# A change to a kernel

A Trainium2 kernel in raw Bass. Each change is traced through the code before it is run; then its result is given, and at the end why.

## The inputs

From the reference program:

~~~python
kernel_name = 'mk_dlrm_tower_d1_rec_r8_325c94'
~~~

The reference program's inputs, by name, type and shape:

~~~text
dense_ctx: float32 [2048, 16]
ids: int32 [2048, 40]
tbl_0: float32 [12500, 64]
tbl_1: float32 [1250, 64]
tbl_2: float32 [1250, 64]
tbl_3: float32 [125000, 64]
tbl_4: float32 [1250, 64]
tbl_5: float32 [12500, 64]
tbl_6: float32 [125000, 64]
tbl_7: float32 [1000, 64]
tbl_8: float32 [1000, 64]
tbl_9: float32 [125000, 64]
tbl_10: float32 [12500, 64]
tbl_11: float32 [1250, 64]
tbl_12: float32 [12500, 64]
tbl_13: float32 [1250, 64]
tbl_14: float32 [1000, 64]
tbl_15: float32 [1250, 64]
tbl_16: float32 [1250, 64]
tbl_17: float32 [1250, 64]
tbl_18: float32 [1250, 64]
tbl_19: float32 [1250, 64]
tbl_20: float32 [1000, 64]
tbl_21: float32 [1000, 64]
tbl_22: float32 [1250, 64]
tbl_23: float32 [1000, 64]
tbl_24: float32 [1250, 64]
tbl_25: float32 [12500, 64]
tbl_26: float32 [12500, 64]
tbl_27: float32 [1250, 64]
tbl_28: float32 [1250, 64]
tbl_29: float32 [12500, 64]
tbl_30: float32 [1250, 64]
tbl_31: float32 [1000, 64]
tbl_32: float32 [1000, 64]
tbl_33: float32 [1000, 64]
tbl_34: float32 [1000, 64]
tbl_35: float32 [1250, 64]
tbl_36: float32 [1250, 64]
tbl_37: float32 [1000, 64]
tbl_38: float32 [1000, 64]
tbl_39: float32 [1250, 64]
W_top1: float32 [796, 512]
b_top1: float32 [512]
W_top2: float32 [512, 256]
b_top2: float32 [256]
W_top3: float32 [256, 1]
L0_rec_W: float32 [780, 64, 64]
~~~

## The kernel

This version passes the check below.

~~~python
import concourse.bass as bass
import concourse.mybir as mybir
import numpy as np
from contextlib import ExitStack
B, F, D, DENSE = 2048, 40, 64, 16
N1, N2 = 512, 256
P128 = 128
GROUPS = 4
GB = B // GROUPS
TILES = GB // P128
PAIRS = F // 2
def unit_list():
    out = []
    for k in reversed(range(PAIRS)):
        out += [(k, jp) for jp in range(PAIRS - 1, k, -1)]
        if k % 2 == 0:
            out.append((k, k))
    return out
UNITS = unit_list()
NU = len(UNITS)
QUADS = NU // 2
ZT = 7
FIRST_QUADS = QUADS - 32 * (ZT // 2)
DENSE_ROW = 16
W_COLS = 2 * D
W_UNITS, W_SLOTS = 10, 3
W_LOADS = NU // W_UNITS
START = {}
for _n, (_k, _jp) in enumerate(UNITS):
    START.setdefault(_k, _n)
START[PAIRS - 1] = 0
def z_part(q):
    return (0, q) if q < FIRST_QUADS else (1 + (q - FIRST_QUADS) // 32, (q - FIRST_QUADS) % 32)
def part_end(p):
    return FIRST_QUADS + 32 * p
def z_place(block, half):
    part, at = z_part(block // 4)
    if part == 0:
        return 32 * (block % 4) + 2 * at + half, 0
    return 32 * (block % 4) + at, 2 * part - 1 + half
def unit_pairs(n):
    k, jp = UNITS[n]
    if k == jp:
        return [(0, 1, 2 * k, 2 * k + 1, False), (1, 0, 2 * k + 2, 2 * k + 3, True)]
    return [(b, h, 2 * k + b, 2 * jp + h, False) for b in range(2) for h in range(2)]
def z_slot(g, t):
    return ZT if t == 0 and g % 2 else t
U_SLOTS, P_SLOTS, STAGE_SLOTS = 3, 12, 6
BATCH = 2
PACE = 6.4
RAMP_UNITS, UNITS_PER_PAIR, PAIR_LEAD = 112, 10, 18
MLP_STEPS = N1 // P128 + N2 // P128 + 1
TOTAL = GROUPS * NU
def tr_at(m):
    g, r = divmod(m, PAIRS)
    if g == 0:
        first = START[PAIRS - 1 - r]
        return first - 0.5 + 0.01 * r if r < 9 else min(first - 4.5, PACE * m - 16)
    return RAMP_UNITS + UNITS_PER_PAIR * (m - PAIRS) + PAIR_LEAD + 0.3
def gather_after(m, i):
    if m < PAIRS:
        return 0
    return RAMP_UNITS + UNITS_PER_PAIR * (m - PAIRS) + i * UNITS_PER_PAIR // (2 * TILES)
def red_at(q):
    batch = 2 * q // BATCH
    return min((batch + 3) * BATCH - 0.5 + 0.0001 * (q % BATCH), TOTAL - 0.4 + 0.0001 * q)
def mlp_at(g, m):
    at = red_at((g + 1) * QUADS - 1)
    if g == GROUPS - 1:
        return at + 0.01 * (m + 1)
    return at + (m + 1) * BATCH + 0.1 + (BATCH if m >= 4 else 0) + (BATCH if m == 6 else 0)
def pe_order():
    steps = [(tr_at(m), ("tr", *divmod(m, PAIRS))) for m in range(GROUPS * PAIRS)]
    steps += [(n, ("main", *divmod(n, NU))) for n in range(TOTAL)]
    steps += [(red_at(q), ("red", *divmod(q, QUADS))) for q in range(GROUPS * QUADS)]
    steps += [(mlp_at(g, m), ("mlp", g, m)) for g in range(GROUPS) for m in range(MLP_STEPS)]
    return [s for _, s in sorted(steps, key=lambda x: x[0])]
PE_STEPS = pe_order()
U_USES = [s for s in PE_STEPS if s[0] != "red"]
U_AT = {s: k for k, s in enumerate(U_USES)}
ZP = 1 + ZT // 2
def act_order():
    steps = [(tr_at(m) + 0.001, ("v", *divmod(m, PAIRS))) for m in range(GROUPS * PAIRS)]
    steps += [(red_at(g * QUADS + part_end(p) - 1) + 0.001, ("z", g, p)) for g in range(GROUPS) for p in range(ZP)]
    steps += [(mlp_at(g, m) + 0.001, ("mlp", g, m)) for g in range(GROUPS) for m in range(MLP_STEPS)]
    return [s for _, s in sorted(steps, key=lambda x: x[0])]
def build(nc, ids, tables, dense_t, w_units, w1, b1, w2, b2, w3, y):
    fp32, i32 = mybir.dt.float32, mybir.dt.int32
    ALU = mybir.AluOpType
    ACT = mybir.ActivationFunctionType
    ctx = ExitStack()
    with ctx:
        def sb(name, shape, dt=fp32):
            return ctx.enter_context(nc.sbuf_tensor(name, shape, dt))
        def sem(name):
            return ctx.enter_context(nc.semaphore(name))
        V = sb("V", [P128, 2, PAIRS, GB])
        wf = sb("wf", [P128, W_SLOTS, W_UNITS * W_COLS])
        P = sb("P", [P128, P_SLOTS, 2, GB])
        z = sb("z", [P128, ZT + 1, GB])
        w1s = sb("w1s", [P128, ZT, N1])
        w2s = sb("w2s", [P128, N1 // P128, N2])
        w3s = sb("w3s", [P128, N2 // P128])
        b1s = sb("b1s", [P128, N1 // P128])
        b2s = sb("b2s", [P128, N2 // P128])
        h1 = sb("h1", [P128, N1 // P128, GB])
        h2 = sb("h2", [P128, N2 // P128, GB])
        ys = sb("ys", [P128, GB])
        stage = sb("stage", [P128, STAGE_SLOTS, TILES, P128])
        idx = sb("idx", [P128, GROUPS * TILES, F], i32)
        ident = sb("ident", [P128, P128])
        sel = sb("sel", [P128, 62])
        half = sb("half", [P128, 63])
        Ups = ctx.enter_context(nc.psum_tensor("Ups", [P128, U_SLOTS, 2, GB], fp32))
        Zps = ctx.enter_context(nc.psum_tensor("Zps", [P128, 2, GB], fp32))
        idx_loaded = sem("idx_loaded")
        consts_loaded = sem("consts_loaded")
        ident_zeroed = sem("ident_zeroed")
        ident_ready = sem("ident_ready")
        sel_zeroed = sem("sel_zeroed")
        sel_ready = sem("sel_ready")
        gathered = [sem(f"gathered{n}") for n in range(STAGE_SLOTS)]
        wf_loaded = [sem(f"wf_loaded{n}") for n in range(W_SLOTS)]
        dense_loaded = sem("dense_loaded")
        tr_done = sem("tr_done")
        main_done = sem("main_done")
        red_done = sem("red_done")
        mlp_done = sem("mlp_done")
        mul_done = sem("mul_done")
        v_done = sem("v_done")
        z_done = sem("z_done")
        mlp_out = sem("mlp_out")
        y_written = sem("y_written")
        block = ctx.enter_context(nc.Block())
        def wait(eng, s, value):
            if value > 0:
                eng.wait_ge(s, value)
        @block.sync
        def _(sp):
            sp.dma_start(idx[:, :, :], ids).then_inc(idx_loaded, 16)
            for c in range(GROUPS * W_LOADS):
                if c == W_SLOTS:
                    for dst, src in (
                        (w1s[:, :, :], w1),
                        (w2s[:, :, :], w2.rearrange("(k p) n -> p k n", p=P128)),
                        (w3s[:, :], w3),
                        (b1s[:, :], b1),
                        (b2s[:, :], b2),
                    ):
                        sp.dma_start(dst, src).then_inc(consts_loaded, 16)
                wait(sp, main_done, (c - W_SLOTS + 1) * W_UNITS)
                x = c % W_LOADS
                sp.dma_start(wf[:, c % W_SLOTS, :], w_units[:, x * W_UNITS * W_COLS:(x + 1) * W_UNITS * W_COLS]
                             ).then_inc(wf_loaded[c % W_SLOTS], 16)
            sp.wait_ge(y_written, 16 * GROUPS)
        @block.gpsimd
        def _(pool):
            pool.memset(ident[:, :], 0.0).then_inc(ident_zeroed, 1)
            pool.wait_ge(ident_zeroed, 1)
            pool.affine_select(out=ident[:, :], in_=ident[:, :], compare_op=ALU.not_equal, fill=1.0, base=0,
                               pattern=[[-1, P128]], channel_multiplier=1).then_inc(ident_ready, 1)
            pool.wait_ge(idx_loaded, 16)
            for m in range(GROUPS * PAIRS):
                g, r = divmod(m, PAIRS)
                wait(pool, tr_done, m - STAGE_SLOTS + 1)
                for t in range(TILES):
                    for f in range(2):
                        wait(pool, mul_done, gather_after(m, 2 * t + f))
                        field = 2 * (PAIRS - 1 - r) + f
                        pool.indirect_dma_start(
                            out=stage[:, m % STAGE_SLOTS, t, D * f:D * f + D], out_offset=None, in_=tables[field][:, :],
                            in_offset=bass.IndirectOffsetOnAxis(ap=idx[:, g * TILES + t, field:field + 1], axis=0),
                        ).then_inc(gathered[m % STAGE_SLOTS], 16)
        @block.scalar
        def _(act):
            for kind, g, x in act_order():
                if kind == "v":
                    m = g * PAIRS + x
                    slot = U_AT[("tr", g, x)] % U_SLOTS
                    act.wait_ge(tr_done, m + 1)
                    wait(act, mul_done, (g - 1) * NU)
                    act.copy(V[:, g % 2, PAIRS - 1 - x, :], Ups[:, slot, 0, :]).then_inc(v_done, 1)
                elif kind == "z":
                    act.wait_ge(red_done, g * QUADS + part_end(x))
                    if g and x:
                        act.wait_ge(mlp_done, (g - 1) * MLP_STEPS + 4)
                    if g > 1 and not x:
                        act.wait_ge(mlp_done, (g - 2) * MLP_STEPS + 4)
                    if x:
                        act.copy(z[:, 2 * x - 1:2 * x + 1, :], Zps[:, :, :]).then_inc(z_done, 1)
                    else:
                        act.copy(z[:, z_slot(g, 0), :], Zps[:, 0, :]).then_inc(z_done, 1)
                        act.wait_ge(z_done, g * ZP + 1)
                        act.dma_start(z[DENSE_ROW:DENSE_ROW + DENSE, z_slot(g, 0), :],
                                      dense_t[:, g * GB:(g + 1) * GB]).then_inc(dense_loaded, 16)
                else:
                    slot = U_AT[("mlp", g, x)] % U_SLOTS
                    if g == 0 and x == 0:
                        act.wait_ge(consts_loaded, 16 * 5)
                    act.wait_ge(mlp_done, g * MLP_STEPS + x + 1)
                    if x < 4:
                        act.activation(h1[:, x, :], Ups[:, slot, 0, :], ACT.Relu, bias=b1s[:, x:x + 1]
                                       ).then_inc(mlp_out, 1)
                    elif x < 6:
                        act.activation(h2[:, x - 4, :], Ups[:, slot, 0, :], ACT.Relu, bias=b2s[:, x - 4:x - 3]
                                       ).then_inc(mlp_out, 1)
                    else:
                        wait(act, y_written, 16 * g)
                        act.copy(ys[0:1, :], Ups[0:1, slot, 0, :]).then_inc(mlp_out, 1)
                        act.wait_ge(mlp_out, (g + 1) * MLP_STEPS)
                        act.dma_start(y[g * GB:(g + 1) * GB, :].rearrange("n o -> o n"), ys[0:1, :]
                                      ).then_inc(y_written, 16)
        @block.vector
        def _(dve):
            dve.memset(sel[:, :], 0.0).then_inc(sel_zeroed, 1)
            dve.wait_ge(sel_zeroed, 1)
            dve.memset(sel[0:D, 30:31], 1.0).then_inc(sel_ready, 1)
            dve.memset(sel[D:P128, 31:32], 1.0).then_inc(sel_ready, 1)
            dve.memset(half[:, :], 0.0).then_inc(sel_zeroed, 1)
            dve.wait_ge(sel_zeroed, 2)
            dve.memset(half[:, 31:32], 1.0).then_inc(sel_ready, 1)
            for n in range(TOTAL):
                g, x = divmod(n, NU)
                k, jp = UNITS[x]
                slot = U_AT[("main", g, x)] % U_SLOTS
                if k == jp:
                    v = V[:, g % 2, k:k + 2, :]
                else:
                    v = V[:, g % 2, jp:jp + 1, :].to_broadcast([P128, 2, GB])
                dve.wait_ge(main_done, n + 1)
                wait(dve, red_done, (n - P_SLOTS) // 2 + 1)
                dve.tensor_tensor(P[:, n % P_SLOTS, :, :], Ups[:, slot, :, :], v, ALU.mult).then_inc(mul_done, 1)
        @block.tensor
        def _(pe):
            pe.wait_ge(ident_ready, 1)
            pe.wait_ge(sel_ready, 3)
            def wait_slot(step):
                k = U_AT[step] - U_SLOTS
                if k < 0:
                    return
                kind, g, x = U_USES[k]
                if kind == "main":
                    pe.wait_ge(mul_done, g * NU + x + 1)
                elif kind == "tr":
                    pe.wait_ge(v_done, g * PAIRS + x + 1)
                else:
                    pe.wait_ge(mlp_out, g * MLP_STEPS + x + 1)
            for step in PE_STEPS:
                kind, g, x = step
                if kind != "red":
                    wait_slot(step)
                    slot = U_AT[step] % U_SLOTS
                if kind == "tr":
                    m = g * PAIRS + x
                    pe.wait_ge(gathered[m % STAGE_SLOTS], 16 * 2 * TILES * (m // STAGE_SLOTS + 1))
                    for t in range(TILES):
                        last = pe.transpose(Ups[:, slot, 0, P128 * t:P128 * (t + 1)], stage[:, m % STAGE_SLOTS, t, :],
                                            ident[:, :])
                    last.then_inc(tr_done, 1)
                elif kind == "main":
                    n = g * NU + x
                    k, jp = UNITS[x]
                    c, u = divmod(n, W_UNITS)
                    if u == 0:
                        pe.wait_ge(wf_loaded[c % W_SLOTS], 16 * (c // W_SLOTS + 1))
                    pe.wait_ge(v_done, g * PAIRS + PAIRS - k)
                    for strip in range(4):
                        for b in range(2):
                            rows, out = slice(D * b, D * b + D), slice(32 * strip, 32 * strip + 32)
                            pair = k + 1 if b and k == jp else k
                            at = u * W_COLS + 32 * strip
                            last = pe.matmul(Ups[out, slot, b, :], wf[rows, c % W_SLOTS, at:at + 32],
                                             V[rows, g % 2, pair, :], start=True, stop=True)
                    last.then_inc(main_done, 1)
                elif kind == "red":
                    part, at = z_part(x)
                    pe.wait_ge(mul_done, g * NU + 2 * x + 2)
                    if at == 0:
                        wait(pe, z_done, g * ZP + part)
                    for strip in range(4):
                        n = g * NU + 2 * x + strip // 2
                        out = slice(32 * strip, 32 * strip + 32)
                        start, stop = at == 0, x + 1 == part_end(part)
                        if part == 0:
                            last = pe.matmul(Zps[out, 0, :], sel[:, 30 - 2 * at:62 - 2 * at],
                                             P[:, n % P_SLOTS, strip % 2, :], start=start, stop=stop)
                            continue
                        for h in range(2):
                            rows = slice(D * h, D * h + D)
                            last = pe.matmul(Zps[out, h, :], half[rows, 31 - at:63 - at],
                                             P[rows, n % P_SLOTS, strip % 2, :], start=start, stop=stop)
                    last.then_inc(red_done, 1)
                elif x < 4:
                    if x == 0:
                        pe.wait_ge(consts_loaded, 16 * 5)
                        pe.wait_ge(dense_loaded, 16 * (g + 1))
                    for k in range(ZT):
                        if x == 0 and k in (0, ZT - 2):
                            pe.wait_ge(z_done, g * ZP + (ZP if k else ZP - 1))
                        last = pe.matmul(Ups[:, slot, 0, :], w1s[:, k, P128 * x:P128 * (x + 1)], z[:, z_slot(g, k), :],
                                         start=k == 0, stop=k == ZT - 1)
                    last.then_inc(mlp_done, 1)
                elif x < 6:
                    for k in range(4):
                        if x == 4:
                            pe.wait_ge(mlp_out, g * MLP_STEPS + k + 1)
                        last = pe.matmul(Ups[:, slot, 0, :], w2s[:, k, P128 * (x - 4):P128 * (x - 3)], h1[:, k, :],
                                         start=k == 0, stop=k == 3)
                    last.then_inc(mlp_done, 1)
                else:
                    for k in range(2):
                        pe.wait_ge(mlp_out, g * MLP_STEPS + 5 + k)
                        last = pe.matmul(Ups[0:1, slot, 0, :], w3s[:, k:k + 1], h2[:, k, :], start=k == 0, stop=k == 1)
                    last.then_inc(mlp_done, 1)
def kernel(**inputs):
    import concourse.bacc as bacc
    from concourse.bass_utils import run_bass_kernel_spmd
    W = np.asarray(inputs["L0_rec_W"])
    W1 = np.asarray(inputs["W_top1"])
    first = {}
    for i in range(F):
        first[i] = sum(F - 1 - a for a in range(i))
    wu = np.zeros((2, D, NU, 2, D), W.dtype)
    w1 = np.zeros((P128, ZT, N1), W1.dtype)
    for n in range(NU):
        for block, half, i, j, turned in unit_pairs(n):
            pair = first[i] + j - i - 1
            wu[block, :, n, half, :] = W[pair].T if turned else W[pair]
            row, tile = z_place(2 * n + block, half)
            w1[row, tile] = W1[pair]
    pairs = F * (F - 1) // 2
    w1[DENSE_ROW:DENSE_ROW + DENSE, 0] = W1[pairs:]
    arrays = {
        "ids": np.ascontiguousarray(np.asarray(inputs["ids"]).reshape(B // P128, P128, F).transpose(1, 0, 2)),
        "dense_t": np.ascontiguousarray(np.asarray(inputs["dense_ctx"]).T),
        "w_units": wu.reshape(P128, NU * W_COLS),
        "w1": w1,
        "b1": np.ascontiguousarray(np.asarray(inputs["b_top1"]).reshape(-1, P128).T),
        "w2": np.ascontiguousarray(inputs["W_top2"]),
        "b2": np.ascontiguousarray(np.asarray(inputs["b_top2"]).reshape(-1, P128).T),
        "w3": np.ascontiguousarray(np.asarray(inputs["W_top3"]).reshape(-1, P128).T),
    }
    for f in range(F):
        arrays[f"tbl_{f}"] = np.ascontiguousarray(inputs[f"tbl_{f}"])
    nc = bacc.Bacc("TRN2", target_bir_lowering=False, num_devices=1)
    t = {k: nc.dram_tensor(k, a.shape, mybir.dt.from_np(a.dtype), kind="ExternalInput").ap()
         for k, a in arrays.items()}
    y = nc.dram_tensor("y", [B, 1], mybir.dt.float32, kind="ExternalOutput").ap()
    build(nc, t["ids"], [t[f"tbl_{f}"] for f in range(F)], t["dense_t"], t["w_units"], t["w1"], t["b1"],
          t["w2"], t["b2"], t["w3"], y)
    r = run_bass_kernel_spmd(nc, [arrays], core_ids=[0])
    return r.results[0]["y"]
~~~

## The check

Each version is built for the chip and then run in the instruction-level simulator with its race detector on. The run must end, and the outputs must be finite and agree with the reference within bounds. A version can fail by a data race, a semaphore race, a deadlock, NaN or inf, wrong values, a read of memory that it has not written, or a refusal by the build. The simulator fills memory that was never written with NaN and refuses most reads of bytes that still belong to an earlier tile.

## Change 1, to the kernel above

~~~diff
--- before.py
+++ after.py
@@ -47,20 +47,20 @@
     return ZT if t == 0 and g % 2 else t
 U_SLOTS, P_SLOTS, STAGE_SLOTS = 3, 12, 6
 BATCH = 2
-PACE = 6.4
-RAMP_UNITS, UNITS_PER_PAIR, PAIR_LEAD = 112, 10, 18
+RAMP_UNITS, UNITS_PER_PAIR, PAIR_LEAD = 130, 10, 14.5
+RUN_PAIRS = 4
 MLP_STEPS = N1 // P128 + N2 // P128 + 1
 TOTAL = GROUPS * NU
 def tr_at(m):
     g, r = divmod(m, PAIRS)
     if g == 0:
         first = START[PAIRS - 1 - r]
-        return first - 0.5 + 0.01 * r if r < 9 else min(first - 4.5, PACE * m - 16)
+        return first - 0.5 + 0.01 * r if r < 9 else min(first - 4.5, 10.2 * r - 48)
     return RAMP_UNITS + UNITS_PER_PAIR * (m - PAIRS) + PAIR_LEAD + 0.3
 def gather_after(m, i):
     if m < PAIRS:
         return 0
-    return RAMP_UNITS + UNITS_PER_PAIR * (m - PAIRS) + i * UNITS_PER_PAIR // (2 * TILES)
+    return int(RAMP_UNITS + UNITS_PER_PAIR * (m - PAIRS + i / (2 * TILES)))
 def red_at(q):
     batch = 2 * q // BATCH
     return min((batch + 3) * BATCH - 0.5 + 0.0001 * (q % BATCH), TOTAL - 0.4 + 0.0001 * q)
@@ -114,6 +114,7 @@
         Ups = ctx.enter_context(nc.psum_tensor("Ups", [P128, U_SLOTS, 2, GB], fp32))
         Zps = ctx.enter_context(nc.psum_tensor("Zps", [P128, 2, GB], fp32))
         idx_loaded = sem("idx_loaded")
+        rested = sem("rested")
         consts_loaded = sem("consts_loaded")
         ident_zeroed = sem("ident_zeroed")
         ident_ready = sem("ident_ready")
@@ -131,6 +132,7 @@
         z_done = sem("z_done")
         mlp_out = sem("mlp_out")
         y_written = sem("y_written")
+        rest = ys[32:64, :]
         block = ctx.enter_context(nc.Block())
         def wait(eng, s, value):
             if value > 0:
@@ -160,6 +162,8 @@
             pool.affine_select(out=ident[:, :], in_=ident[:, :], compare_op=ALU.not_equal, fill=1.0, base=0,
                                pattern=[[-1, P128]], channel_multiplier=1).then_inc(ident_ready, 1)
             pool.wait_ge(idx_loaded, 16)
+            pool.wait_ge(ident_ready, 1)
+            rests = 0
             for m in range(GROUPS * PAIRS):
                 g, r = divmod(m, PAIRS)
                 wait(pool, tr_done, m - STAGE_SLOTS + 1)
@@ -171,6 +175,10 @@
                             out=stage[:, m % STAGE_SLOTS, t, D * f:D * f + D], out_offset=None, in_=tables[field][:, :],
                             in_offset=bass.IndirectOffsetOnAxis(ap=idx[:, g * TILES + t, field:field + 1], axis=0),
                         ).then_inc(gathered[m % STAGE_SLOTS], 16)
+                        if m >= RUN_PAIRS or (t, f) == (TILES - 1, 1):
+                            rests += 1
+                            pool.memset(rest, 0.0).then_inc(rested, 1)
+                            pool.wait_ge(rested, rests)
         @block.scalar
         def _(act):
             for kind, g, x in act_order():
~~~

### Trace

1. Hunks in order.
 - Constants: `PACE` goes. `RAMP_UNITS` 112→130, `PAIR_LEAD` 18→14.5, new `RUN_PAIRS = 4`.
 - `tr_at`: group 0, r≥9 uses `10.2 * r - 48`. This moves PE and ACT step order and the `Ups` slots through `U_AT`.
 - `gather_after`: new `int(...)` rounding. This changes the `mul_done` values Pool waits for.
 - New semaphore `rested`, and new view `rest = ys[32:64, :]`, 32 partitions × 512 fp32 of existing `ys`.
 - Pool: extra `wait_ge(ident_ready, 1)`, counter `rests`, and a `memset(rest)` with a wait after gathers.

2. Unit starts. k=18 has 2 units, then 2,4,4,6,6,8,8,10,10,12,12,14,14,16,16,18,18,20, so NU=200. START: k=18:0, 17:2, 16:4, 15:8, 14:12, 13:18, 12:24, 11:32, 10:40, 9:50, 8:60, 7:72, 6:84, 5:98, 4:112, 3:128, 2:144, 1:162, 0:180. QUADS=100, FIRST_QUADS=4.

3. Group 0 transposes.
 - r=0..8 are unchanged: -0.5, -0.49, 1.52, ..., 31.58.
 - r=9: min(35.5, 43.8)=35.5. Then r=10: 45.5, r=11: 55.5, r=12: 67.5, r=13: 79.5, r=14: 93.5.
 - r=15: min(107.5, 105)=105. Then r=16: 115.2, r=17: 125.4, r=18: 135.6, r=19: 145.8.
 - Each precedes its START (r=19 needs 180), so `v_done, g * PAIRS + PAIRS - k` asks only for earlier transposes.

4. Later groups: 130+14.5+0.3+10(m-20). m=20 gives 144.8, m=21 154.8, m=40 344.8, m=79 734.8. Relative to the group start this is -55.2+10r. The tightest places are r=9: 34.8 against 40, r=10: 44.8 against 50, r=11: 54.8 against 60. All precede their first use. But m=20 at 144.8 now comes before m=19 at 145.8. The counting semaphores number by m, so the inversion needs a full trace.

5. PE order there is main 144, tr 20, main 145, red 70 (2·70+5.5=145.5), tr 19, main 146. ACT order is v(1,0), then v(0,19). Before tr 20, `tr_done` is 19; tr 20 makes it 20 and tr 19 makes it 21. ACT's `act.wait_ge(tr_done, m + 1)` for m=20 asks 21. Does PE reach tr 19 without that ACT copy?
 - Main 145: its slot predecessor three uses back is main 143, so `mul_done` 144. Its `v_done` need is 18 (k=2), from r≤17.
 - Red 70: part 3, at=2, so no `z_done` wait; `mul_done` 142.
 - Tr 19: slot predecessor main 144, `mul_done` 145. `gathered[1]` ≥ 16·8·4=512, filled by m=1,7,13,19, which Pool issues before m=20.
 None asks for v(1,0). Tr 19 runs, `tr_done`=21, and ACT copies both.

6. Main 146 follows with its slot predecessor tr 20: `v_done >= 21`. ACT brings 20 after v(1,0) and 21 after v(0,19), both free to run. Main 148 reuses tr 19's slot and asks only `v_done >= 20`, which v(1,0) alone would satisfy. Question: can it overwrite too soon? PE has already passed 21 at main 146, so the copy of tr 19 is finished. Main 180 (k=0) asks 20 and is covered likewise. DVE reads V through `main_done`, after PE's waits.

7. Stage reuse under the inversion. Gather m=25 writes slot 25%6=1, last read by tr 19, and waits `tr_done` ≥ 20, which tr 20 alone meets. That wait is too weak. The other wait is `gather_after(25, 0)` = 130+50 = 180 on `mul_done`. Multiply number 180 (unit 179) needs `main_done` 180, and PE issued main 179 after main 146, which waited for `v_done` 21. That followed ACT's wait for `tr_done` 21, that is, tr 19 complete. A semaphore chain therefore orders read before write. m=24 wants 19 (tr 18 done) and m=26 wants 21 (tr 20 done); both are exact.

8. Can gathers and transposes deadlock?
 - For m=20, i=0..7, the waits are 130,131,132,133,135,136,137,138; i/8 is exact in floating point and `int` gives an integer. Mains 0..144 are on PE before tr 20, so `mul_done` 138 is reachable.
 - Multiply n=137 needs `red_done` 63, that is red 62 at 129.5, earlier still.
 - Pool's `tr_done` wait for m=20 is 15, tr 14 at 93.5.
 - Each later m shifts by 10 on both sides. The last, m=79, waits 728 at most and is transposed at 734.8.
 Group 0 gathers return 0 and use only `tr_done`. No cycle appears.

9. V reuse: v of group g waits `mul_done >= (g-1)*200`. V[g%2] was last read by group g-2, whose multiplies end exactly there, and each multiply follows its matmul. For g=2, m=40 sits at 344.8, well past 200.

10. Slots against mlp and z steps. PE and ACT still sort on the same keys (+0.001), and `U_AT` supplies slot numbers to all three engines. mlp 0 of group 0 is at 203.5001+2.1=205.6001; transposes after 144.8 end in .8, so no tie reverses ACT against PE. ACT's v(1,r) waits only on earlier PE work, and m=39 (334.8) precedes m=40, so there is no second inversion.

11. The memset. `rest` covers ys partitions 32 to 63; ACT writes `ys[0:1, :]` and its DMA reads row 0 only. They share free-dimension offsets but no partition. Nothing reads `rest`, so no unwritten read arises. GpSimd may write SBUF; the operand is fp32 and starts at partition 32. Row 0 belongs to Q7 core 0 and 32..63 to cores 2 and 3.

12. `rested`: m<4 gives one memset each (t,f)=(3,1), that is 4; m≥4 gives 76·8=608; total 612. Each `wait_ge(rested, rests)` follows its own increment, so consecutive memsets on the same bytes are ordered by semaphore. Only Pool increments it. The value is below the existing 1792 that `gathered` reaches. Memsets against descriptor generation only cost time.

13. The added wait on `ident_ready` is for Pool's own earlier increment, with value 1 reached once. `PACE` has no remaining use in the printed lines. No SBUF or PSUM is added.

14. Weighing. The riskiest new access is gather m=25 into stage slot 1 while tr 19 might still read it, because `tr_done` counts the inverted pair. It is closed by `wait(pool, mul_done, gather_after(m, 2 * t + f))` at 180, through main 146's `v_done` 21. The inversion at ACT also resolves without a cycle, and the memset touches idle partitions. Arithmetic and operand values are unchanged. The forecast is a pass, with residual doubt about the detector's handling of the inversion.

Verdict before the run: it passes the check (chance of passing: 87 in 100).

### Result

The version passed the check. It also gave the right result on a Trainium2 chip.

## Why change 1 passed

A near version deadlocked:

~~~text
DeadlockException: Deadlock detected!
simulate(): machine quiescent with 37 timeline(s) still parked — deadlock:
  Core 0: PE waits for ACT, ACT waits for PE.
  Core 0: PE is stuck at I-13170 (Matmult, kernel.py:280): v_done (Sem122) is 47 and must be >= 48. ACT I-4090 (TensorCopy, kernel.py:190) would add 1, but comes 1 instruction after I-4089, where ACT is stuck; 32 more instructions would add to it.
  Core 0: ACT is stuck at I-4089 (EventSemaphore, just before kernel.py:190): tr_done (Sem117) is 47 and must be >= 48. PE I-13202 (Matmult, kernel.py:265) would add 1, bu
~~~

From that version to this one:

~~~diff
--- before.py
+++ after.py
@@ -48,5 +48,5 @@
 U_SLOTS, P_SLOTS, STAGE_SLOTS = 3, 12, 6
 BATCH = 2
-RAMP_UNITS, UNITS_PER_PAIR, PAIR_LEAD = 130, 10.4, 14.5
+RAMP_UNITS, UNITS_PER_PAIR, PAIR_LEAD = 130, 10, 14.5
 RUN_PAIRS = 4
 MLP_STEPS = N1 // P128 + N2 // P128 + 1
~~~

On PE, each group's transposes must come before the mains that read their pairs. A main waits `pe.wait_ge(v_done, g * PAIRS + PAIRS - k)`, and PE issues its steps sorted by key, which is `tr_at` for a transpose and the unit number for a main. For groups 1 to 3, `RAMP_UNITS + UNITS_PER_PAIR * (m - PAIRS) + PAIR_LEAD + 0.3` with 10 gives 10r - 55.2 from the group's start, the same in each group because 20 pairs times 10 is NU = 200. The smallest lead is 5.2 units, at r = 9, 10 and 11.

With 10.4 each group slips 8 further. Group 2 starts at -47.2, so m=47 (r=7, pair 12) lands at 425.6, while its first main is 400 + 24 = 424. Main 424 needs `v_done` 48. PE parks there at 47. ACT waits for `tr_done` 48, which the message places at a later PE instruction, I-13202. With 10 the same transpose sits at 414.8.

The code gives this rule: a wait cannot be met by work queued behind it on the same engine. The one inversion left, tr 20 before tr 19, closes because no PE step between them needs the copy of tr 20, and main 146 then waits for `v_done` 21.

The trace in hindsight. The forecast was right. Step 4 decided it: it set the transposes against their first uses, the order the near version breaks. Steps 5 to 7 close the inversion and the weak `tr_done` wait of m=25. Step 1 is false where it lays the changed `mul_done` values to the new rounding: with `UNITS_PER_PAIR` at 10 both forms round alike, and it is `RAMP_UNITS` that moves the values. Step 10 is false in "ACT's v(1,r) waits only on earlier PE work": v(1,0), at 144.801, waits for `tr_done` 21, which tr 19 supplies at 145.8, as step 5 had found. Step 11 is false in "32..63 to cores 2 and 3": cores count from the operand's start partition, so this memset runs on cores 0 and 1; neither touches row 0. Step 14 ranks the m=25 gather as riskiest and leaves the 5.2-unit lead out. The result settles the doubt about the detector and the inversion.

To carry over. When a spacing constant in a statically sorted engine order changes, recompute for every group the position of each producer against the first consumer that waits for it on the same engine. A spacing that does not match the group length drifts, and may fail only in a later group.
